# A change to a kernel

A Trainium2 kernel in Tile for eight cores. Each change is traced through the code before it is run; then its result is given, and at the end why.

## The inputs

From the reference program:

~~~python
kernel_name = 'mk_decoder_postln_d1_seqx_r4_f30bfd'
~~~

The reference program's inputs, by name, type and shape, before any split over the cores:

~~~text
x: bfloat16 [4, 512, 256]
ctx_1024: bfloat16 [4, 64, 256]
L0_attn_w_q: bfloat16 [256, 256]
L0_attn_w_k: bfloat16 [256, 256]
L0_attn_w_v: bfloat16 [256, 256]
L0_attn_w_o: bfloat16 [256, 256]
L0_xattn_wq: bfloat16 [256, 256]
L0_xattn_bq: bfloat16 [256]
L0_xattn_wk: bfloat16 [256, 256]
L0_xattn_bk: bfloat16 [256]
L0_xattn_wv: bfloat16 [256, 256]
L0_xattn_bv: bfloat16 [256]
L0_xattn_wo: bfloat16 [256, 256]
L0_xattn_bo: bfloat16 [256]
L0_ffn_router_w: bfloat16 [8, 256]
L0_ffn_w1: bfloat16 [8, 1024, 256]
L0_ffn_w2: bfloat16 [8, 256, 1024]
~~~

## The kernel

This version passes the check below.

~~~python
import concourse.bass as bass
import concourse.tile as tile
from concourse import mybir
from concourse.libnrt import PhysicalAddress, fabric_of
from concourse.masks import make_identity
BF = mybir.dt.bfloat16
F32 = mybir.dt.float32
I32 = mybir.dt.int32
ALU = mybir.AluOpType
ACT = mybir.ActivationFunctionType
AX = mybir.AxisListType
ET = mybir.EngineType
EIGHT = ("core_a", "core_b", "hbm")
FOUR = ("core_a", "core_b")
def input_shard_spec():
    return {
        "x": (FOUR, None, None),
        "ctx_1024": (FOUR, None, None),
        "L0_ffn_w1": (EIGHT, None, None),
        "L0_ffn_w2": (EIGHT, None, None),
    }
def kernel(tc, ins, outs):
    nc = tc.nc
    out = outs[0]
    x, ctx = ins["x"], ins["ctx_1024"]
    half = nc.sync.partition_id() % 2
    V, A, G, PE = nc.vector, nc.scalar, nc.gpsimd, nc.tensor
    ALONE = 4
    with tc.tile_pool(name="w", bufs=1) as W, tc.tile_pool(name="s", bufs=2) as S, tc.tile_pool(name="e", bufs=12) as E, \
            tc.tile_pool(name="h", bufs=6) as H, tc.tile_pool(name="p", bufs=1, space=bass.MemoryType.PSUM) as P:
        def psS():
            return P.tile([128, 1024], F32, name="ps_s", tag="s", bufs=2)
        def psM(dt=F32):
            return P.tile([128, 512 if dt == F32 else 1024], dt, name="ps_m", tag="m", bufs=2)
        def psO(dt=F32):
            return P.tile([128, 512 if dt == F32 else 1024], dt, name="ps_o", tag="o", bufs=1)
        def psA():
            return P.tile([128, 512], F32, name="ps_a", tag="a", bufs=1)
        def psL(dt=F32):
            return P.tile([128, 1024 if dt == F32 else 2048], dt, name="ps_l", tag="s", bufs=2)
        xin = W.tile([128, 4, 256], BF, name="xin")
        xown = W.tile([128, 2, 256], BF, name="xown")
        sw = W.tile([128, 4, 2, 256], BF, name="sw")
        xw = W.tile([128, 4, 2, 256], BF, name="xw")
        w1n = W.tile([128, 8, 256], BF, name="w1n")
        w2n = W.tile([128, 2, 1024], BF, name="w2n")
        ctxn = W.tile([64, 256], BF, name="ctxn")
        rwn = W.tile([8, 256], BF, name="rwn")
        bqk = W.tile([128, 2, 2], BF, name="bqk")
        bv = W.tile([1, 256], BF, name="bv")
        bo = W.tile([1, 256], BF, name="bo")
        def ldw(eng, dst, i, n):
            eng.dma_start(out=dst[:, i], in_=ins[n].rearrange("(c p) d -> p c d", p=128))
        ldw(A, sw, 1, "L0_attn_w_k")
        ldw(A, sw, 0, "L0_attn_w_q")
        for i in range(2):
            nc.sync.dma_start(out=xin[:, 2 * i:2 * i + 2, :], in_=x[0, 256 * i:256 * i + 256, :].rearrange("(c p) d -> p c d", p=128))
        A.preload_act_table_set("natural_log_exp_and_others")
        A.dma_start(out=w1n[:], in_=ins["L0_ffn_w1"][0].rearrange("(c p) d -> p c d", p=128))
        nc.sync.dma_start(out=w2n[:], in_=ins["L0_ffn_w2"][0].rearrange("(c p) d -> p c d", p=128))
        ldw(nc.sync, sw, 2, "L0_attn_w_v")
        ldw(nc.sync, sw, 3, "L0_attn_w_o")
        nc.sync.dma_start(out=xown[:], in_=x[0, bass.ds(half * 256, 256), :].rearrange("(c p) d -> p c d", p=128))
        nc.sync.dma_start(out=ctxn[:], in_=ctx[0])
        for i, n in ((1, "k"), (2, "v"), (0, "q"), (3, "o")):
            nc.sync.dma_start(out=xw[:, i], in_=ins["L0_xattn_w" + n].rearrange("(c p) d -> p c d", p=128))
        for i, n in enumerate(("q", "k")):
            nc.sync.dma_start(out=bqk[:, i], in_=ins["L0_xattn_b" + n].rearrange("(c p) -> p c", p=128))
        nc.sync.dma_start(out=bv[:], in_=ins["L0_xattn_bv"].rearrange("(o d) -> o d", o=1))
        nc.sync.dma_start(out=bo[:], in_=ins["L0_xattn_bo"].rearrange("(o d) -> o d", o=1))
        nc.sync.dma_start(out=rwn[:], in_=ins["L0_ffn_router_w"][:, :])
        kc = W.tile([1, 6], I32, name="kc")
        for i, v in enumerate((1, 128, 2, 8, 4, 256)):
            V.memset(kc[:, i:i + 1], v)
        junk = W.tile([128, 512], BF, name="junk")
        V.memset(junk[:], 0.0)
        def warm(ps, n, lhsT, rhs):
            for _ in range(n):
                PE.matmul(ps, lhsT, rhs, start=True, stop=True)
        ident = W.tile([128, 128], BF, name="ident")
        make_identity(nc, ident[:])
        pi = W.tile([128, 1], I32, name="pi")
        G.iota(pi[:], pattern=[[0, 1]], base=0, channel_multiplier=1)
        cg = W.tile([128, 8], F32, name="cg")
        G.iota(cg[:], pattern=[[1, 8]], base=0, channel_multiplier=0, allow_small_or_imprecise_dtypes=True)
        pg = W.tile([128, 1], I32, name="pg")
        V.tensor_scalar(pg[:], pi[:], 4, None, op0=ALU.logical_shift_right)
        pgf = W.tile([128, 1], F32, name="pgf")
        V.tensor_copy(pgf[:], pg[:])
        rowm = W.tile([128, 8], F32, name="rowm")
        V.tensor_scalar(rowm[:], cg[:], pgf[:], None, op0=ALU.is_equal)
        par1 = W.tile([128, 1], I32, name="par1")
        V.tensor_scalar(par1[:], pg[:], 1, None, op0=ALU.bitwise_and)
        msk = W.tile([128, 2], F32, name="msk")
        V.tensor_copy(msk[:, 1:2], par1[:])
        V.tensor_scalar(msk[:, 0:1], par1[:], -1.0, 1.0, op0=ALU.mult, op1=ALU.add)
        shift = W.tile([128, 1], F32, name="shift")
        G.memset(shift[:], -76.0)
        nhalf = W.tile([128, 1], F32, name="nhalf")
        G.memset(nhalf[:], -0.5)
        epst = W.tile([128, 1], F32, name="epst")
        G.memset(epst[:], 1e-5)
        va = W.tile([128, 4, 16, 17], BF, name="va")
        G.memset(va[:, :, :, 16:17], 1.0)
        ones = W.tile([128, 128], BF, name="ones")
        G.memset(ones[:], 1.0)
        v2b = W.tile([128, 8, 2, 17], BF, name="v2b")
        G.memset(v2b[:], 0.0)
        G.memset(v2b[0:64, :, 0, 16:17], 1.0)
        G.memset(v2b[64:128, :, 1, 16:17], 1.0)
        ebase = W.tile([128, 8], F32, name="ebase")
        G.memset(ebase[:], 2.718281828459045)
        tri = W.tile([128, 128], F32, name="tri")
        G.iota(tri[:], pattern=[[1, 128]], base=0, channel_multiplier=-1, allow_small_or_imprecise_dtypes=True)
        ups = W.tile([128, 128], BF, name="ups")
        G.tensor_scalar(ups[:], tri[:], 0.0, None, op0=ALU.is_gt)
        iof = W.tile([128, 128], F32, name="iof")
        G.iota(iof[:], pattern=[[1, 128]], base=1, channel_multiplier=0, allow_small_or_imprecise_dtypes=True)
        io1 = W.tile([128, 128], BF, name="io1")
        G.tensor_copy(io1[:], iof[:])
        NY = 3
        ySs = [W.tile([128, 4, 128], BF, name=f"yS{i}") for i in range(NY)]
        for i in range(NY):
            G.memset(ySs[i][:], 0.0)
        xT = W.tile([128, 2, 512], BF, name="xT")
        swT = W.tile([128, 4, 2, 256], BF, name="swT")
        kT = W.tile([128, 2, 2, 512], BF, name="kT")
        qs = W.tile([128, 2, 256], BF, name="qs")
        qz = W.tile([128, 2, 4, 256], BF, name="qz")
        V.memset(qz[:, 0].rearrange("p a b -> p (a b)"), 0.0)
        G.memset(qz[:, 1].rearrange("p a b -> p (a b)"), 0.0)
        rec = W.tile([128, 4, 16], F32, name="rec")
        ctxT = W.tile([128, 2, 128], BF, name="ctxT")
        rwT = W.tile([128, 2, 8], BF, name="rwT")
        k2T = W.tile([128, 2, 64], BF, name="k2T")
        k2b = W.tile([128, 2, 8, 64], BF, name="k2b")
        bqf = W.tile([128, 2, 2], F32, name="bqf")
        x2 = W.tile([128, 2, 256], BF, name="x2")
        Pm = W.tile([128, 2, 8, 128], BF, name="Pm")
        ws = W.tile([128, 2, 8], F32, name="ws")
        GT = W.tile([128, 2, 8, 128], BF, name="GT")
        xg = W.tile([128, 8, 4, 128], BF, name="xg")
        wown = [W.tile([128, 2048], BF, name=f"wown{i}") for i in range(2)]
        wall = [W.tile([128, 8, 2048], BF, name=f"wall{i}") for i in range(2)]
        res = W.tile([128, 2, 256], BF, name="res")
        rall = [W.tile([128, 8, 256], BF, name=f"rall{t}") for t in range(2)]
        def transposes(ps, srcs, w=128):
            for i, s in enumerate(srcs):
                p = s.shape[0]
                PE.transpose(ps[:s.shape[1], i * w:i * w + p], s, ident[:p, :p])
        def swtr(i, copy):
            ps = psM(BF)
            transposes(ps, [sw[:, i, t, c * 128:(c + 1) * 128] for c in range(2) for t in range(2)])
            copy(swT[:, i].rearrange("p c d -> p (c d)"), ps[:, 0:512])
        def xtr(i, copy):
            ps = psL(BF)
            transposes(ps, [xin[:, 2 * i + t, c * 128:(c + 1) * 128] for c in range(2) for t in range(2)])
            copy(xT[:, :, i * 256:i * 256 + 256], ps[:, 0:512].rearrange("p (c q) -> p c q", c=2))
        pqs = {}
        def qproj(c):
            pqs[c] = pq = psO()
            for k in range(2):
                PE.matmul(pq[:, 0:256], swT[:, 0, k, c * 128:(c + 1) * 128], xT[:, k, bass.ds(qoff, 256)], start=k == 0, stop=k == 1)
            if c == 0:
                for j in range(2):
                    r = slice(32 * j, 32 * j + 32)
                    V.tensor_copy(qz[r, c, j, 0:128], pq[r, 0:128])
            V.tensor_copy(qs[:, c, :], pq[:, 0:256])
            for j in (2, 3) if c == 0 else range(4):
                r = slice(32 * j, 32 * j + 32)
                V.tensor_copy(qz[r, c, j, :], qs[r, c, :])
        def kproj(c):
            pk = psM()
            for k in range(2):
                PE.matmul(pk[:], swT[:, 1, k, c * 128:(c + 1) * 128], xT[:, k, :], start=k == 0, stop=k == 1)
            for par in range(2):
                if c:
                    V.tensor_scalar(kT[:, c, par, :], pk[:], msk[:, par:par + 1], None, op0=ALU.mult)
                else:
                    A.activation(kT[:, c, par, :], pk[:], ACT.Copy, scale=msk[:, par:par + 1])
        def qrest():
            for j in range(2):
                r = slice(32 * j, 32 * j + 32)
                V.tensor_copy(qz[r, 0, j, 128:256], qs[r, 0, 128:256])
        es = {}
        pos_ = {}
        def scores(i):
            t, c, par, jj = i >> 3, (i >> 2) & 1, (i >> 1) & 1, i & 1
            ps = psS()
            for kt in range(4):
                PE.matmul(ps[:, kt * 256:kt * 256 + 256].rearrange("p (j q) -> p j q", j=2), kT[:, c, par, kt * 128:(kt + 1) * 128],
                          qz[:, c, 2 * jj:2 * jj + 2, t * 128:(t + 1) * 128], start=True, stop=True)
            e = E.tile([128, 4, 2, 128], BF, name="e")
            A.activation(e[:].rearrange("p a b c -> p (a b c)"), ps[:], ACT.Exp, scale=0.25, bias=shift[:])
            es[i] = e
        def norm(po, a, t, kind, h0, n):
            v = po.rearrange("p (h d) -> p h d", d=17)
            r = rec[:, kind * 2 + t, h0:h0 + n]
            V.reciprocal(r, v[:, :, 16])
            V.tensor_tensor(a.rearrange("p (h d) -> p h d", d=16), v[:, :, 0:16], r.unsqueeze(2).to_broadcast([128, n, 16]), op=ALU.mult)
        at = [S.tile([128, 256], BF, name="at") for _ in range(2)]
        aT = [S.tile([128, 2, 128], BF, name="aT") for _ in range(2)]
        def av(i):
            t, c, par, jj = i >> 3, (i >> 2) & 1, (i >> 1) & 1, i & 1
            if i % 4 == 0:
                pos_[t, c] = psA()
            po = pos_[t, c]
            for j2 in range(2):
                h = 4 * jj + 2 * j2 + par
                for kt in range(4):
                    PE.matmul(po[:, h * 17:h * 17 + 17], es[i][:, kt, j2, :], va[:, kt, c * 8 + h, :], start=kt == 0, stop=kt == 3)
            if i % 4 == 3:
                norm(po[:, 0:136], at[t][:, c * 128:(c + 1) * 128], t, 0, c * 8, 8)
        def avT(t, c):
            pt = psO(BF)
            transposes(pt, [at[t][:, c * 128:(c + 1) * 128]])
            V.tensor_copy(aT[t][:, c, :], pt[:, 0:128])
        def ln(src, dst, on_act):
            for _ in ln_parts(src, dst, on_act):
                pass
        def ln_parts(src, dst, on_act, act_applies=False):
            st = S.tile([128, 6], F32, name="ln_st")
            V.bn_stats(st[:], src)
            mv = S.tile([128, 2], F32, name="ln_mv")
            V.bn_aggr(mv[:], st[:])
            rs = S.tile([128, 1], F32, name="ln_rs")
            if on_act:
                A.activation(rs[:], mv[:, 1:2], ACT.Ln, bias=epst[:])
                A.activation(rs[:], rs[:], ACT.Exp, scale=-0.5)
            else:
                V.tensor_scalar(rs[:], mv[:, 1:2], 1e-5, None, op0=ALU.add)
                G.tensor_tensor(rs[:], rs[:], nhalf[:], op=ALU.pow)
            yield
            if act_applies:
                nb = S.tile([128, 1], F32, name="ln_nb")
                V.tensor_scalar(nb[:], mv[:, 0:1], rs[:], -1.0, op0=ALU.mult, op1=ALU.mult)
                A.activation(dst, src, ACT.Identity, scale=rs[:], bias=nb[:])
            else:
                V.tensor_scalar(dst, src, mv[:, 0:1], rs[:], op0=ALU.subtract, op1=ALU.mult)
        def gates(t, pe):
            zs = S.tile([128, 1], F32, name="zs")
            wr = S.tile([128, 8], BF, name="wr")
            V.tensor_reduce(zs[:], pe[:], axis=AX.X, op=ALU.add)
            V.reciprocal(zs[:], zs[:])
            V.tensor_scalar(wr[:], pe[:], zs[:], None, op0=ALU.mult)
            yield
            pw = psO() if t else psM()
            for e in range(8):
                PE.matmul(pw[:, e:e + 1], Pm[:, t, e, :], wr[:, e:e + 1], start=True, stop=True)
            if t and om:
                pf = pw[0:1, 8:9]
                PE.matmul(pf, om.pop()[:], ones[:, 0:1], start=True, stop=True)
                V.tensor_scalar(bad[:], pf, 127.5, None, op0=ALU.is_lt)
            V.tensor_copy(ws[:, t, :], pw[:, 0:8])
            yield
            for g in range(0, 8, 4 if t else 8):
                es = range(g, g + (4 if t else 8))
                pt = psO(BF) if t else psL(BF)
                transposes(pt, [Pm[:, t, e, :] for e in es])
                gt = GT[:, t, g:es[-1] + 1].rearrange("p a b -> p (a b)")
                V.tensor_copy(gt[:, 0:512], pt[:, 0:512])
                if not t:
                    A.copy(gt[:, 512:1024], pt[:, 512:1024])
                yield
        def chain(t, slow=False):
            pool = psL if t else psM
            late = psO if t else psM
            ps = pool()
            PE.matmul(ps[:, 0:256], ident[:], xown[:, t, :], start=True, stop=False)
            for k in range(2):
                PE.matmul(ps[:, 0:256], aT[t][:, k, :], swT[:, 3, k, :], start=False, stop=k == 1)
            x1 = S.tile([128, 256], BF, name="x1")
            seen[t] = aT[t][:, 1, :]
            yield from ln_parts(ps[:, 0:256], x1[:], slow)
            yield
            pt = pool(BF)
            transposes(pt, [x1[:, 0:128], x1[:, 128:256]])
            x1T = S.tile([128, 2, 128], BF, name="x1T")
            V.tensor_copy(x1T[:].rearrange("p a b -> p (a b)"), pt[:, 0:256])
            seen[t] = x1[:, 0:128]
            yield
            pq = pool()
            for c in range(2):
                for k in range(2):
                    PE.matmul(pq[:, c * 128:c * 128 + 128], xw[:, 0, k, c * 128:(c + 1) * 128], x1T[:, k, :], start=k == 0, stop=k == 1)
            q2T = S.tile([128, 2, 128], BF, name="q2T")
            e2 = S.tile([128, 8, 128], BF, name="e2")
            e2s[t] = e2
            seen[t] = x1T[:, 1, :]
            for c in range(2):
                V.tensor_scalar(q2T[:, c, :], pq[:, c * 128:c * 128 + 128], bqf[:, 0, c:c + 1], None, op0=ALU.add)
            yield
            for c in range(2):
                px = pool()
                if slow:
                    PE.matmul(px[:, 0:512], q2T[:, c, :], k2b[:, c].rearrange("p a b -> p (a b)"), start=True, stop=True)
                    pxv = px[:, 0:512].rearrange("p (h k) -> p h k", h=8)
                    mx = S.tile([128, 8], F32, name="mx")
                    V.tensor_reduce(mx[:], pxv, axis=AX.X, op=ALU.max)
                    d = S.tile([128, 8, 64], F32, name="d", bufs=1)
                    V.tensor_tensor(d[:], pxv, mx[:].unsqueeze(2).to_broadcast([128, 8, 64]), op=ALU.subtract)
                    ex = S.tile([128, 512], BF, name="ex", bufs=1)
                    A.activation(ex[:], d[:].rearrange("p a b -> p (a b)"), ACT.Exp, scale=0.25)
                    px = psO(BF)
                    transposes(px, [ex[:, j * 128:(j + 1) * 128] for j in range(4)])
                    V.tensor_copy(e2[:, c * 4:c * 4 + 4, :].rearrange("p a b -> p (a b)"), px[:, 0:512])
                    continue
                for j in range(4):
                    PE.matmul(px[:, j * 128:j * 128 + 128], k2b[:, c, 2 * j:2 * j + 2, :].rearrange("p a b -> p (a b)"), q2T[:, c, :], start=True, stop=True)
                A.activation(e2[:, c * 4:c * 4 + 4, :].rearrange("p a b -> p (a b)"), px[:, 0:512], ACT.Exp, scale=0.25)
            yield
            po = late()
            for cj in range(8):
                PE.matmul(po[:, cj * 34:cj * 34 + 34], e2[:, cj, :], v2b[:, cj].rearrange("p a b -> p (a b)"), start=True, stop=True)
            seen[t] = e2[:, 7, :]
            a2 = S.tile([128, 256], BF, name="a2")
            norm(po[:, 0:272], a2[:], t, 1, 0, 16)
            yield
            pt = late(BF)
            transposes(pt, [a2[:, 0:128], a2[:, 128:256]])
            a2T = S.tile([128, 2, 128], BF, name="a2T")
            V.tensor_copy(a2T[:].rearrange("p a b -> p (a b)"), pt[:, 0:256])
            seen[t] = a2[:, 0:128]
            yield
            ps = late()
            PE.matmul(ps[:, 0:256], ident[:], x1[:], start=True, stop=False)
            PE.matmul(ps[:, 0:256], ones[0:1, :], bo[:], start=False, stop=False)
            for k in range(2):
                PE.matmul(ps[:, 0:256], a2T[:, k, :], xw[:, 3, k, :], start=False, stop=k == 1)
            seen[t] = a2T[:, 1, :]
            yield from ln_parts(ps[:, 0:256], x2[:, t, :], slow)
            yield
            pt = late(BF)
            transposes(pt, [x2[:, t, 0:128], x2[:, t, 128:256]])
            x2T = S.tile([128, 2, 128], BF, name="x2T")
            V.tensor_copy(x2T[:].rearrange("p a b -> p (a b)"), pt[:, 0:256])
            seen[t] = x2[:, t, 0:128]
            yield
            pr = late()
            for k in range(2):
                PE.matmul(pr[:, 0:8], x2T[:, k, :], rwT[:, k, :], start=k == 0, stop=k == 1)
            seen[t] = x2T[:, 1, :]
            lg = S.tile([128, 8], F32, name="lg")
            V.tensor_copy(lg[:], pr[:, 0:8])
            m8 = S.tile([128, 8], F32, name="m8")
            V.max(m8[:], lg[:])
            cnt = S.tile([128, 8], BF, name="cnt")
            V.tensor_scalar(cnt[:], lg[:], m8[:, 1:2], None, op0=ALU.is_ge)
            pe = S.tile([128, 8], F32, name="pe")
            V.tensor_scalar(pe[:], lg[:], m8[:, 0:1], None, op0=ALU.subtract)
            if slow or t == 0:
                A.activation(pe[:], pe[:], ACT.Exp)
                pes[t] = pe
            else:
                G.tensor_tensor(pe[:], ebase[:], pe[:], op=ALU.pow)
            gate[t] = gates(t, pe)
            yield
            pc = late()
            PE.matmul(pc[:, 0:8], ups[:], cnt[:], start=True, stop=True)
            PE.matmul(pc[:, 8:16], ones[:], cnt[:], start=True, stop=True)
            if t:
                V.tensor_tensor(nreg[1][:], pc[0:1, 8:16], c0[:], op=ALU.max)
            else:
                V.tensor_scalar(nreg[0][:], pc[0:1, 8:8 + ALONE], 1.0, None, op0=ALU.max)
                V.tensor_scalar(c0[:, ALONE:], pc[0:1, 8 + ALONE:16], 1.0, None, op0=ALU.max)
            pos = S.tile([128, 8], F32, name="pos")
            V.scalar_tensor_tensor(pos[:], pc[:, 0:8], 1.0, cnt[:], op0=ALU.add, op1=ALU.mult)
            place = lambda e: V.tensor_scalar(Pm[:, t, e, :], io1[:], pos[:, e:e + 1], None, op0=ALU.is_equal)
            order = [*range(ALONE, 8), *range(ALONE)] if t else range(8)
            for e in order[:2]:
                place(e)
            yield
            if t:
                shapes(t)
                yield
            for i, e in enumerate(order):
                if t == 0 and i == 2:
                    shapes(0)
                    yield
                    place(2)
                    place(3)
                    yield
                elif t == 0 and i == 4:
                    for f in order[4:]:
                        place(f)
                    yield
                elif t and i < 3:
                    place(order[2 * i + 2])
                    place(order[2 * i + 3])
                pd = (late if i < 6 else psM)()
                for k in range(2):
                    w = 128 if e < ALONE else 256
                    PE.matmul(pd[:, k * w:k * w + 128], x2[:, t, k * 128:(k + 1) * 128], Pm[:, t, e, :], start=k == 0, stop=True, skip_group_check=True)
                src = pd[:, 0:2 * w].rearrange("p (k s) -> p k s", k=2)[:, :, 0:128]
                if e < ALONE:
                    dst = xg[:, e, 2 * t:2 * t + 2, :]
                    if t:
                        dst, src = dst.shape_from_register(DR[e]), src.shape_from_register(DR[e])
                else:
                    dst = xg[:, e].rearrange("p (k t) s -> p k t s", k=2)[:, :, t]
                    if t:
                        dst, src = dst.shape_from_register(DR[e]), src.shape_from_register(DR[e])
                (V.tensor_copy if t else A.copy)(dst, src)
                yield
        gate, SR, DR, e2s, pes, seen, hots = {}, {}, {}, {}, {}, {}, []
        zb = W.tile([128, 1], F32, name="zb")
        zj = W.tile([128, 1], F32, name="zj")
        def shapes(t):
            why = "a tile has 128 tokens"
            for et, eng in ((ET.DVE, V), (ET.PE, PE), (ET.Activation, A)):
                one, big, two, eight, four, wide = KC[et]
                _, ns = nc.values_load_multi_w_load_instructions(nreg[t][:], engines=[et], min_val=0, max_val=128, skip_runtime_bounds_check_because=why)
                def regs(first, es, dim):
                    r = [eng.shape_register(first + i) for i in range(len(es))]
                    for g in range(0, len(es), 4):
                        eng.move_shape(r[g:g + 4], [[(one, ns[e]), dim, (one, one), (one, one)] for e in es[g:g + 4]])
                    return dict(zip(es, r))
                alone = {ET.DVE: (big, two), ET.PE: (one, one), ET.Activation: (big, eight)}[et]
                both = {ET.DVE: (big, four), ET.PE: (big, two), ET.Activation: (big, eight)}[et]
                SR[et, t] = regs(4 * t, range(ALONE), alone)
                if t:
                    if et == ET.DVE:
                        DR.update(SR[et, t])
                        DR.update(regs(12, range(ALONE, 8), (wide, two)))
                    SR[et, 2] = regs(8, range(ALONE, 8), both)
        KC = {}
        def consts():
            for et in (ET.PE, ET.Activation, ET.DVE):
                KC[et] = nc.values_load_multi_w_load_instructions(kc[0:1, :], engines=[et], min_val=1, max_val=256, skip_runtime_bounds_check_because="constants")[1]
        c0 = W.tile([1, 8], F32, name="c0")
        G.memset(c0[:], 1.0)
        nreg = [W.tile([1, n], I32, name=f"nreg{n}") for n in (ALONE, 8)]
        def flipw(j, src, copy=V.tensor_copy):
            ps = psO(BF)
            transposes(ps, src)
            copy(wown[j // 2][:, j % 2 * 1024:(j % 2 + 1) * 1024], ps[:])
        def xprep():
            ps = psM(BF)
            for c in range(2):
                PE.transpose(ps[:, c * 64:c * 64 + 64], ctxn[:, c * 128:(c + 1) * 128], ident[0:64, 0:64])
                PE.transpose(ps[:, 128 + c * 8:136 + c * 8], rwn[:, c * 128:(c + 1) * 128], ident[0:8, 0:8])
            V.tensor_copy(ctxT[:].rearrange("p a (r b) -> p a r b", r=2), ps[:, 0:128].rearrange("p (a b) -> p a b", a=2).unsqueeze(2).to_broadcast([128, 2, 2, 64]))
            V.tensor_copy(rwT[:].rearrange("p a b -> p (a b)"), ps[:, 128:144])
            G.tensor_copy(bqf[:], bqk[:])
            yield
            ps = psM()
            for c in range(2):
                for k in range(2):
                    PE.matmul(ps[:, c * 64:c * 64 + 64], xw[:, 1, k, c * 128:(c + 1) * 128], ctxT[:, k, 0:64], start=k == 0, stop=k == 1)
            for c in range(2):
                V.tensor_scalar(k2T[:, c, :], ps[:, c * 64:c * 64 + 64], bqf[:, 1, c:c + 1], None, op0=ALU.add)
                G.tensor_tensor(k2b[:, c], k2T[:, c, :].unsqueeze(1).to_broadcast([128, 8, 64]), rowm[:].unsqueeze(2).to_broadcast([128, 8, 64]), op=ALU.mult)
            yield
            ps = psO()
            for k in range(2):
                PE.matmul(ps[:, 0:256], ctxT[:, k, :], xw[:, 2, k, :], start=k == 0, stop=False)
            PE.matmul(ps[:, 0:256], ones[0:1, 0:128], bv[:], start=False, stop=True)
            for r in range(2):
                o = ps[r * 64:r * 64 + 64, 0:256]
                pv = o.rearrange("p (s r d) -> p s r d", s=8, r=2)
                V.tensor_copy(v2b[r * 64:r * 64 + 64, :, r, 0:16], pv[:, :, r, :])
            yield
        def vprep():
            swtr(2, V.tensor_copy)
            yield
            for g in range(2):
                ps = psM()
                for i in range(2):
                    kt = 2 * g + i
                    for k in range(2):
                        PE.matmul(ps[:, i * 256:i * 256 + 256], xT[:, k, kt * 128:(kt + 1) * 128], swT[:, 2, k, :], start=k == 0, stop=k == 1)
                V.tensor_copy(va[:, 2 * g:2 * g + 2, :, 0:16], ps[:].rearrange("p (t h d) -> p t h d", t=2, d=16))
                yield
        def bcast(i):
            with tc.collective(replica_groups=[list(range(8))], shared_outs=[wall[i][:]], sems=1, stream=f"w{i}") as cc:
                (recv,) = cc.sems
                inc = cc.remote_dma_broadcast_einops(wall[i][:], wown[i][:], remote_sem=recv, repeat="R p f -> S p R f")
                cc.wait_inc(recv, inc, acquire=[wall[i][:]])
        step = lambda g, n=1: [next(g, None) for _ in range(n)]
        w1s = [[w1n[:, t, j * 128:(j + 1) * 128] for t in range(8)] for j in range(2)]
        w2s = [[w2n[:, c, h * 128:(h + 1) * 128] for h in range(j * 4, j * 4 + 4) for c in range(2)] for j in range(2)]
        vp, xp, ch = vprep(), xprep(), [chain(0), chain(1)]
        def hot(n, cols=128):
            if not hots:
                hots.append(psA())
            warm(hots[0][:, 0:cols], n, seen[1], junk[:, 0:cols])
        w1T = wall[0][:].rearrange("p e (k h) -> p e k h", k=2)
        w2T = wall[1][:].rearrange("p e (h d) -> p e h d", h=8)
        hts, yvs, acc, om = {}, {}, [], []
        bad = W.tile([1, 1], I32, name="bad")
        def check_sums():
            ok = S.tile([128, 64], F32, name="ok")
            rv = rec[:].rearrange("p a b -> p (a b)")
            V.tensor_scalar(ok[:], rv, 1e-36, None, op0=ALU.is_ge)
            V.scalar_tensor_tensor(ok[:], rv, 1e33, ok[:], op0=ALU.is_le, op1=ALU.mult)
            om = S.tile([128, 1], BF, name="om")
            V.tensor_reduce(om[:], ok[:], axis=AX.X, op=ALU.min)
            return om
        def zero():
            V.scalar_tensor_tensor(zb[:], e2s[1][:, 7, 0:1], 0.0, pes[0][:, 0:1], op0=ALU.mult, op1=ALU.mult)
            A.activation(zj[:], zb[:], ACT.Gelu)
        def up(u):
            t, e = u
            rp, ra = SR[ET.PE, t][e], SR[ET.Activation, t][e]
            for hq in range(2 if t == 2 else 1):
                ph = psS()
                if t == 2:
                    phv = ph[:].rearrange("p (i t s) -> p i t s", i=4, t=2)
                    rhs = [xg[:, e, 2 * k:2 * k + 2, :] for k in range(2)]
                else:
                    phv = ph[:].rearrange("p (i s) -> p i s", i=8)
                    rhs = [xg[:, e, 2 * t + k, :] for k in range(2)]
                for i in range(phv.shape[1]):
                    hc = hq * 4 + i
                    for k in range(2):
                        PE.matmul(phv[:, i].shape_from_register(rp), w1T[:, e, k, hc * 128:hc * 128 + 128], rhs[k].shape_from_register(rp), start=k == 0, stop=k == 1)
                hT = H.tile([128, 8, 128], BF, name="hT")
                A.activation(hT[:].shape_from_register(ra), ph[:].rearrange("p (a s) -> p a s", s=128).shape_from_register(ra), ACT.Gelu, bias=zb[:])
                hts[u, hq] = hT
                yield
        def down(u):
            t, e = u
            rp, rv = SR[ET.PE, t][e], SR[ET.DVE, t][e]
            n = 4 if t == 2 else 2
            py = psM()[:, 0:n * 128].rearrange("p (a s) -> p a s", s=128)
            pyv = py.rearrange("p (c t) s -> p c t s", c=2) if t == 2 else py
            for hq in range(n // 2):
                for i in range(16 // n):
                    hc = hq * 4 + i
                    hT = hts[u, hq][:, 2 * i:2 * i + 2, :] if t == 2 else hts[u, hq][:, i, :]
                    for c in range(2):
                        PE.matmul(pyv[:, c].shape_from_register(rp), w2T[:, e, hc, c * 128:c * 128 + 128], hT.shape_from_register(rp),
                                  start=(hc == 0 and c == 0), stop=hc == 7, skip_group_check=True)
                if hq == n // 2 - 1:
                    yS = ySs[seq.index(u) % NY][:, 0:n, :]
                    V.tensor_copy(yS.shape_from_register(rv), py.shape_from_register(rv))
                yield
        def flip(u):
            t, e = u
            pt = (psO if t else psM)(BF)
            yS = ySs[seq.index(u) % NY]
            ts = range(2) if t == 2 else (t,)
            transposes(pt, [yS[:, c * len(ts) + i, :] for i in range(len(ts)) for c in range(2)])
            yv = S.tile([128, 2, 256], BF, name="yv", bufs=4)
            for i, tt in enumerate(ts):
                V.tensor_scalar(yv[:, i, :], pt[:, i * 256:i * 256 + 256], ws[:, tt, e:e + 1], None, op0=ALU.mult)
            yvs[u] = yv
        def resid(t):
            if t == 0:
                acc.append(psA())
            PE.matmul(acc[-1][:, t * 256:t * 256 + 256], ident[:], x2[:, t, :], start=t == 0, stop=False, skip_group_check=True)
        def comb(u):
            t, e = u
            for i, tt in enumerate(range(2) if t == 2 else (t,)):
                PE.matmul(acc[-1][:, tt * 256:tt * 256 + 256], GT[:, tt, e, :], yvs[u][:, i, :], start=False, stop=u == seq[-1], skip_group_check=True)
        seq = [(0, e) for e in range(ALONE)] + [(2, e) for e in range(ALONE, 8)] + [(1, e) for e in range(ALONE)]
        ch0 = lambda n=1: step(ch[0], n)
        ch1 = lambda n=1: step(ch[1], n)
        with tc.manual_schedule(engines={ET.PE}):
            qoff = (nc.tensor.partition_id() % 2) * 256
            consts()
            warm(psS()[:, 0:512], 3, junk[:, 0:128], junk[:])
            swtr(1, V.tensor_copy)
            xtr(0, A.copy)
            xtr(1, V.tensor_copy)
            swtr(0, V.tensor_copy)
            qproj(0)
            kproj(0)
            scores(0)
            scores(1)
            kproj(1)
            qproj(1)
        qrest()
        flips = w1s + w2s
        F = lambda f: lambda: flipw(f, flips[f])
        vps, X, C = (lambda: step(vp)), (lambda: step(xp)), ch0
        plan = {
            0: [vps],
            1: [F(0)],
            2: [vps],
            3: [F(1), lambda: bcast(0)],
            4: [vps],
            5: [lambda: swtr(3, V.tensor_copy), X],
            6: [0, 1],
            7: [2, 3],
            8: [4, 5],
            9: [(0, 0), 6, 7],
            10: [X, (0, 1)],
            11: [8, C],
            12: [9, 10, F(2)],
            13: [11, C],
            14: [12, (1, 0), C],
            15: [13, 14, 15, (1, 1), ch1, lambda: flipw(3, flips[3], A.copy), lambda: bcast(1), C, C, ch1, X],
        }
        upg = [up(u) for u in seq]
        N = len(seq)
        def U(i):
            step(upg[i])
        with tc.manual_schedule(engines={ET.PE, ET.DVE}):
            for i in range(16):
                if i < 14:
                    scores(i + 2)
                for f in plan[i]:
                    if isinstance(f, int):
                        av(f)
                    elif isinstance(f, tuple):
                        avT(*f)
                    else:
                        f()
            hot(5)
            ch1()
            hot(3)
            ch1()
            ch0()
            hot(4)
            ch1()
            ch0()
            hot(5)
            ch1()
            seen[1] = e2s[1][:, 3, :]
            ch0()
            hot(3)
            ch1()
            hot(5)
            ch0()
            ch1()
            ch0()
            hot(5)
            ch0()
            hot(12)
            ch0()
            zero()
            hot(9)
            ch0(2)
            hot(6)
            ch1()
            ch1()
            ch0()
            ch0()
            hot(2)
            ch1()
            hot(2)
            U(0)
            U(1)
            ch0(2)
            hot(2)
            ch1()
            step(down(seq[0]))
            ch0()
            step(gate[0])
            hot(5)
            ch1()
            U(2)
            ch1()
            U(3)
            ch1()
            ch0()
            step(gate[0])
            step(down(seq[1]))
            step(gate[0])
            U(4)
            ch1()
            step(down(seq[2]))
            ch0()
            flip(seq[0])
            ch1()
            U(4)
            step(gate[1])
            ch0()
            ch1()
            flip(seq[1])
            resid(0)
            comb(seq[0])
            U(5)
            om.append(check_sums())
            step(down(seq[3]))
            ch0()
            ch1()
            flip(seq[2])
            step(gate[1])
            ch1()
            comb(seq[1])
            ch1()
            fin = ln_parts(acc[-1][:, 0:256], res[:, 0, :], False, True)
            for i in range(4, N + 1):
                dn = down(seq[i]) if i < N else iter(())
                un = upg[i + 1] if i + 1 < N else iter(())
                if i in (10, 11):
                    step(fin)
                if i == 4:
                    step(gate[1])
                step(un)
                step(dn)
                if i == 6:
                    resid(1)
                flip(seq[i - 1])
                if i == 4:
                    step(gate[1])
                step(upg[6] if i == 4 else un)
                step(dn)
                if i < 10:
                    comb(seq[i - 2])
                elif i == 12:
                    for u in seq[8:]:
                        comb(u)
            ln(acc[-1][:, 256:512], res[:, 1, :], False)
        def slow_attention(t):
            for c in range(2):
                po = psA()
                for h in range(8):
                    ps = psS()
                    PE.matmul(ps[:, 0:512], qz[:, c, h >> 1, t * 128:(t + 1) * 128], kT[:, c, h & 1, :], start=True, stop=True)
                    nm = S.tile([128, 1], F32, name="nm")
                    V.tensor_reduce(nm[:], ps[:, 0:512], axis=AX.X, op=ALU.max)
                    V.tensor_scalar(nm[:], nm[:], -0.25, None, op0=ALU.mult)
                    ex = S.tile([128, 512], BF, name="ex", bufs=1)
                    A.activation(ex[:], ps[:, 0:512], ACT.Exp, scale=0.25, bias=nm[:])
                    pt = psM(BF)
                    transposes(pt, [ex[:, kt * 128:(kt + 1) * 128] for kt in range(4)])
                    eT = S.tile([128, 512], BF, name="eT", bufs=1)
                    V.tensor_copy(eT[:], pt[:, 0:512])
                    for kt in range(4):
                        PE.matmul(po[:, h * 17:h * 17 + 17], eT[:, kt * 128:(kt + 1) * 128], va[:, kt, c * 8 + h, :], start=kt == 0, stop=kt == 3)
                norm(po[:, 0:136], at[t][:, c * 128:(c + 1) * 128], t, 0, c * 8, 8)
                avT(t, c)
        def slow_path():
            for t in range(2):
                slow_attention(t)
                step(chain(t, True), 40)
                step(gate[t], 5)
            resid(0)
            resid(1)
            for u in seq:
                step(up(u), 3)
                step(down(u), 3)
                flip(u)
                comb(u)
            for t in range(2):
                ln(acc[-1][:, t * 256:t * 256 + 256], res[:, t, :], True)
        DISP = (ET.PE, ET.Activation, ET.DVE)
        regs = {et: nc.values_load_multi_w_load_instructions(bad[0:1, 0:1], engines=[et], min_val=0, max_val=1, skip_runtime_bounds_check_because="a flag")[1][0] for et in DISP}
        for arm in tc.Switch(regs, 2):
            if arm == 1:
                slow_path()
        of = out.rearrange("b s d -> (b s) d").rearrange("(r t p) d -> p r t d", r=8, t=2)
        fabric = fabric_of("TRN2")
        def route(src, dst):
            return fabric.reachable_engines(src.rid, src.se_id, dst.rid, dst.se_id)
        with tc.collective(replica_groups=[list(range(8))], shared_outs=[r[:] for r in rall], sems=2, stream="out") as cc:
            for arm in tc.SwitchCoreId([ET.Pool, ET.SP], n=128):
                chip = [PhysicalAddress.from_rid_pnc(arm.pa.rid, p) for p in range(8)]
                root = next(p for p in chip if p.to_logical() % 8 == 0)
                rank = arm.logical % 8
                if rank:
                    for t in range(2):
                        cc.remote_dma(rall[t][:, rank, :], res[:, t, :], remote_sem=cc.sems[t], dma_engine_mask=route(arm.pa, root), pid=root.pnc, routing_id=root.rid)
                else:
                    cc.wait_entry_barrier(synchronizes=[r[:] for r in rall])
                    nc.sync.dma_start(out=of[:, 0, :, :], in_=res[:])
                    got = sum(route(p, root).bit_count() for p in chip if p.to_logical() % 8)
                    for t in range(2):
                        cc.wait_inc(cc.sems[t], got, acquire=[rall[t][:]])
                        nc.sync.dma_start(out=of[:, 1:8, t, :], in_=rall[t][:, 1:8, :])
~~~

## The check

Each version is built for the chip and then run in the instruction-level simulator with its race detector on. The run must end, and the outputs must be finite and agree with the reference within bounds. A version can fail by a data race, a semaphore race, a deadlock, NaN or inf, wrong values, a read of memory that it has not written, or a refusal by the build. The simulator fills memory that was never written with NaN and refuses most reads of bytes that still belong to an earlier tile. Tile gives a tile its slot at its first write; tiles of one tag take their slots in the order in which the code first writes them, while other ready work may be reordered; a deadlock over slots is found when the kernel is built. The race detector takes semaphore waits and drains, with what follows from them, as order. Queue order serves between TensorE's matmuls and transposes, except in the row-tile case below; on another engine it does not order a compute instruction's write after an earlier compute instruction's read, whatever the distance. It also counts as data races, when nothing orders them, two engines on one PSUM bank and 32-partition quadrant, reads included; two matmuls from different row tiles of one tiling mode into one bank and quadrant; and two Pool instructions in which different Q7 cores both read or both write the same 16 partitions, the cores being counted from each operand's start partition. A wait on an engine's compute instruction covers its earlier compute instructions. Most reads of SBUF or PSUM bytes last written under another tensor's name are refused, padding included.

## Change 1, to the kernel above

~~~diff
--- before.py
+++ after.py
@@ -646,19 +646,21 @@
             hot(2)
             ch1()
             step(down(seq[0]))
+            hot(3)
+            ch1()
+            hot(2)
+            U(2)
+            ch1()
+            U(3)
+            ch0()
+            ch1()
+            step(down(seq[1]))
+            hot(2)
             ch0()
             step(gate[0])
-            hot(5)
-            ch1()
-            U(2)
-            ch1()
-            U(3)
-            ch1()
-            ch0()
+            hot(6)
+            U(4)
             step(gate[0])
-            step(down(seq[1]))
-            step(gate[0])
-            U(4)
             ch1()
             step(down(seq[2]))
             ch0()
~~~

### Trace

1. Diff, hunk by hunk (a single hunk after `step(down(seq[0]))`).
   - Added block: `hot(3)`, `ch1()`, `hot(2)`, `U(2)`, `ch1()`, `U(3)`, `ch0()`, `ch1()`, `step(down(seq[1]))`, `hot(2)`. Touches tags a, s, m, o, the registers made by `shapes(1)`, `xg`, `hT` and `ySs[1]`.
   - Kept `ch0()` and `step(gate[0])`. They now follow that block.
   - Removed: `hot(5)`, three `ch1()`, `U(2)`, `U(3)`, one `ch0()`.
   - Added `hot(6)` and `U(4)` before the kept `step(gate[0])`.
   - Removed after it: `step(down(seq[1]))`, `step(gate[0])`, `U(4)`.

2. Is the chain 1 count kept? Calls up to `step(down(seq[0]))`: two in plan[15], then ten more, so 12 yields are used, the twelfth ending with `place` of e=4 and e=5. The next three calls are 13 (`shapes(1)`), 14 (scatter e=4) and 15 (e=5), and the call after `U(4)` is 16 (e=6). The old text also had three there and one after `U(4)`. The count is kept.

3. Does `U(4)` have its inputs? `seq[4]` is (2,4), so it needs `SR[ET.PE, 2][4]` and `xg[:, 4]` of both tiles. Registers come from `SR[et, 2] = regs(8, range(ALONE, 8), both)` in chain 1 step 13. Tile 1 of e=4 comes in step 14. Chain 0 has used 18 steps before the hunk: 15 is `shapes(0)`, 17 is e=2, 18 is e=3. The two calls in the hunk are 19 (`place` of 4..7) and 20 (e=4, `A.copy` into `xg`). Both precede `U(4)` in the text, so Tile tracks the dependency. `U(2)` and `U(3)` need steps 17 and 18, which are already done.

4. Can the new order lock a slot? `U(2)`, `U(3)` and `U(4)` each take a psS slot of two, freed by the Gelu. `down(seq[1])` takes psM and is freed by `V.tensor_copy(yS...)`; chain 0 step 20 takes psM, freed by `A.copy`; chain 1 steps 14 and 15 take psO, freed by `V.tensor_copy`. Each reader is traced right after its matmuls, before the next allocation of that tag, and ScalarE's work is not pinned. No cycle appears. For `ySs`, `down(seq[1])` uses index 1, untouched since its memset.

5. Do the warming matmuls stay legal? `hot` writes `hots[0]`, the psA tile, from `seen[1] = x2T[:, 1, :]`, written in chain 1 step 10. `resid(0)` takes the next psA tile only later, after the last `hot`. They write bytes nobody reads, in TensorE queue order.

6. Are all stages of `gates(0, ...)` still driven? For t=0 its yields are: first after `wr`; second after `V.tensor_copy(ws[:, t, :], pw[:, 0:8])`; third after the loop `for g in range(0, 8, 4 if t else 8)`, one trip. That trip alone holds the transposes of `Pm[:, 0, e, :]`, `V.tensor_copy(gt[:, 0:512], pt[:, 0:512])` and `A.copy(gt[:, 512:1024], pt[:, 512:1024])`. The old text had three `step(gate[0])`; the new text has two: the kept one before `hot(6)` and the kept one after `U(4)`. The second stops at the `ws` yield.

7. Is a third step elsewhere? Later lines in the main path step only `gate[1]`. `slow_path` has `step(gate[t], 5)`, but that drives a new generator made by `chain(t, True)`, in a Switch arm placed after the main path. Nothing memsets `GT`. The suspicion stands: `GT[:, 0]` has no writer in the main path.

8. Who reads it? `comb(seq[0])` issues `PE.matmul(acc[-1][...], GT[:, tt, e, :], ...)` with tt=0, e=0, and the same holds for `comb(seq[1])` to `comb(seq[7])`. Has even `GT[:, 1]` been written by then? `gate[1]` takes its first step before `flip(seq[1])`, its second after `flip(seq[2])`, its third at i == 4. So at `comb(seq[0])` the tile `GT` has had no write at all. The Trainium skill does not say how the builder reports this; the printed rule is that unwritten memory may not be read.

9. Does anything else in the tail break? `flip(seq[0])` reads `ws[:, 0, 0:1]`, written by the second gate step, which precedes it. `yvs` and `resid(0)` are unchanged. That closes.

10. Weighing: the reordering of `U`, `down` and the chains holds on its data and slots. The missing third `step(gate[0])` is certain on every schedule: the transposed permutation of tile 0 is never formed, and the combine matmul loads it. The forecast is a read of never-written memory at `comb(seq[0])`, with NaN a consequence only if that read were let through.

Verdict before the run: it reads memory that it has not written, or goes out of bounds (chance of passing: 3 in 100).

### Result

The version read memory that it had not written, or went out of bounds.

~~~text
concourse.bass_interp.WorkerFailure: Worker process crashed during simulation: 1 (exit code 1), 2 (exit code 1), 4 (exit code 1), 5 (exit code 1), 6 (exit code 1), 7 (exit code 1)
Worker 1 raised RuntimeError: Attempt to read data for sbuf tensor GT_217 (id: 55) accessed memory that's uninitialized
(The other workers' errors are in this exception's `raised`, and on stderr.)
~~~

## Trying a fix

Steps 6 to 8 found it: worker 1's message names GT_217 (id 55), the tile GT, which lacks its third step(gate[0]) before comb(seq[0]) reads it. The repair must supply that step; directly after the second, every tile-0 Pm is placed and the change's order stays.

~~~diff
--- before.py
+++ after.py
@@ -662,4 +662,5 @@
             U(4)
             step(gate[0])
+            step(gate[0])
             ch1()
             step(down(seq[2]))
~~~

The third step fills all eight blocks of GT[:, 0] before comb(seq[0]). It takes one more tag s slot after U(4), freed by a vector copy and a scalar copy traced at once; U(3) and U(4) free theirs by Gelu, and the six hT buffers suffice. Chain counts already match. The remaining risk is a second fault in the moved down(seq[1]) or warming matmuls, hidden so far, which seems small. Chance of passing: 93 in 100.

The patched version passed the check.

The pass confirms that one further `step(gate[0])` before `comb(seq[0])` was all that the check missed; the patched version was not run on a chip. The patch cures the fault, since the tile 0 placement matrices are now transposed into `GT` as before the change. It keeps the change's whole order and gives up only the omission itself.

## Why change 1 failed

The rule that decides the case is the check's refusal to read memory that the version has not written; the missing writer is plain in the code. Before the change, three calls of `step(gate[0])` matched the three yields of `gates(0, ...)`, so the third call wrote `GT[:, 0]` before `comb(seq[0])` read it. A chip would be harmed too (not run): by the code, the combine for tile 0 would multiply by whatever bytes SBUF held, giving wrong outputs.

The trace in hindsight. The forecast was right. Step 6 decided it by its count of yields against calls; step 7 ruled out another main-path writer, and step 8 found the reader. The recount agrees: chain 1 has 12 calls before the hunk, chain 0 has 18, and `gate[1]` has taken one step before `comb(seq[0])`. The result settles how unwritten `GT` is reported: the read itself is refused. The pass of the patched version fits the closing of steps 3 and 4, since it keeps the same order of `U`, `down` and chain calls.

To carry over. When a change reshuffles calls that advance a generator, count the calls per generator against its yields, and check that every segment whose writes are read later still runs before the first reader of those writes; here the last segment is the only main-path writer of `GT[:, 0]`.
